# A change to a kernel

A Trainium2 kernel in raw Bass for eight cores. Each change is traced through the code before it is run; then its result is given, and at the end why.

## The inputs

From the reference program:

~~~python
kernel_name = 'mk_flamingo_gated_d1_seqx_r4_1bb2ea'
~~~

The reference program's inputs, by name, type and shape, before any split over the cores:

~~~text
x: float32 [4, 512, 256]
ctx_1024: float32 [4, 1601, 256]
g_xattn: float32 [1]
g_ffn: float32 [1]
L0_xattn_wq: float32 [256, 256]
L0_xattn_bq: float32 [256]
L0_xattn_wk: float32 [256, 256]
L0_xattn_bk: float32 [256]
L0_xattn_wv: float32 [256, 256]
L0_xattn_bv: float32 [256]
L0_xattn_wo: float32 [256, 256]
L0_xattn_bo: float32 [256]
L0_ffn_Wr: float32 [256, 8]
L0_ffn_br: float32 [8]
L0_ffn_W1: float32 [8, 256, 1024]
L0_ffn_b1: float32 [8, 1024]
L0_ffn_W2: float32 [8, 1024, 256]
L0_ffn_b2: float32 [8, 256]
~~~

## The kernel

This version passes the check below. Parts that the changes do not touch are left out, as marked.

~~~python
import concourse.bass as bass
from concourse import mybir
from contextlib import ExitStack
fp32 = mybir.dt.float32
f32r = mybir.dt.float32r
bf16 = mybir.dt.bfloat16
ALU = mybir.AluOpType
ACT = mybir.ActivationFunctionType
AX = mybir.AxisListType
NCORES = 8
H = 16
def flamingo_rows(nc, x, ctxT, wq, wk, wv, wo, cols, rows, Wr, W1, W2, b2, out):
    D = b2.shape[1]
    E = b2.shape[0]
    DK = D // H
    KT = D // 128
    ST = x.shape[1] // D
    S = 128 * ST
    F = W1.shape[2] // KT
    FT = F // 128
    T = ctxT.shape[1] // KT
    EPS = 1e-5
    THRESH = 1e-9
    TW = T + T % 2
    NCH = 4
    CHUNK = [0] + [TW - (NCH - 1 - c) * (TW // NCH // 2 * 2) for c in range(NCH)]
    CW = max(CHUNK[c + 1] - CHUNK[c] for c in range(NCH))
    HALF_AT = CHUNK[NCH // 2]
    TP = 128
    TN = -(-T // TP)
    KPARTS = (0, 0, 1)
    QPARTS = (0, 1, 0)
    NB = len(KPARTS)
    SLOTS = 4
    HR_ = DK * SLOTS
    MAX_HI, MAX_LO = NB, SLOTS + NB
    HG = 2
    NG = H // HG
    GP = 128 // (HG * DK)
    STRIP = 32
    VC = DK + 1
    PAR = 128 // (HG * STRIP)
    STEPS = -(-TN // PAR)
    PR = 4
    BK, BQ, BV, B1 = 0, KT, 2 * KT, 3 * KT
    NCOLS = 3 * KT + E * FT
    BO, BR, GX, GF = 0, D, D + E, D + E + 1
    NROWS = D + E + 2
    def tile_rows(n):
        return min(TP, T - n * TP)
    def step_tiles(step):
        return range(PAR * step, min(PAR * step + PAR, TN))
    def chunk(c):
        return slice(CHUNK[c], CHUNK[c + 1])
    def width(c):
        return CHUNK[c + 1] - CHUNK[c]
    def real_width(c):
        return min(CHUNK[c + 1], T) - CHUNK[c]
    with ExitStack() as es:
        def buf(stack, name, shape, dt=fp32):
            return stack.enter_context(nc.sbuf_tensor(name, shape, dt))
        sems = {}
        def S_(name):
            if name not in sems:
                sems[name] = es.enter_context(nc.semaphore(name))
            return sems[name]
        psum = es.enter_context(nc.psum_tensor("psum", [128, 8 * 512], fp32))
        bank = [psum[:, 512 * i:512 * i + 512] for i in range(8)]
        slot = [psum[:, 0:1024], psum[:, 1024:2048]]
        pv_acc = bank[7]
        fold = buf(es, "fold", [128, HG * STRIP])
        ident_r = buf(es, "ident_r", [128, 128], f32r)
        warm_bf = buf(es, "warm_bf", [128, 128], bf16)
        cols_c = buf(es, "cols_c", [128, NCOLS + 128])
        ident = cols_c[:, NCOLS:NCOLS + 128]
# ... lines 76 to 90 left out
        wr_lo = buf(es, "wr_lo", [128, KT, E], f32r)
        b2_sb = buf(es, "b2_sb", [E, D])
        v_sb = buf(es, "v_sb", [128, TN, H, VC])
        o_sb = buf(es, "o_sb", [128, S])
        a_st = buf(es, "a_st", [128, ST, D])
        aT_hi = buf(es, "aT_hi", [128, KT, S], f32r)
        aT_lo = buf(es, "aT_lo", [128, KT, S], f32r)
        mx2 = buf(es, "mx2", [128, 2, ST, HG, NCH])
        mx = buf(es, "mx", [128, ST, HG])
        mpad = buf(es, "mpad", [128, ST, HG, HR_], f32r)
        rec = buf(es, "rec", [128, ST, HG])
        xs, zz, z2, gate, mean, tau_k, root, size_r, half_c = [
            buf(es, n, [128, ST, E]) for n in ("xs", "zz", "z2", "gate", "mean", "tau_k", "root", "size_r", "half_c")]
        ranked = buf(es, "ranked", [128, ST, E])
        powers, sums, carry = [buf(es, n, [128, 2, ST, E]) for n in ("powers", "sums", "carry")]
        br_half = buf(es, "br_half", [128, E])
        tau, total = [buf(es, n, [128, ST, 1]) for n in ("tau", "total")]
        gT = buf(es, "gT", [E, S])
        early = ExitStack()
        ctx_raw = buf(early, "ctx_raw", [128, KT * TW])
        cT_hi = buf(early, "cT_hi", [128, KT, TW], f32r)
# ... lines 112 to 126 left out
        NKEEP = 1
        HR = 4
        att = ExitStack()
        k_st = buf(att, "k_st", [128, NG, TW], f32r)
        q_st = buf(att, "q_st", [128, NG, S], f32r)
        prob = [buf(att, f"prob{i}", [128, PAR, HG, S]) for i in range(PR)]
        att.close()
        w1.append([buf(es, "w1_hi1", [128, KT, F], f32r), buf(es, "w1_lo1", [128, KT, F], f32r)])
        w2.append([buf(es, "w2_hi1", [128, FT, D], f32r), buf(es, "w2_lo1", [128, FT, D], f32r)])
# ... lines 136 to 139 left out
        JOBS = [("x",), ("k", 0, 0), ("k", 1, 0), ("q",), ("k", 0, 1), ("v", 0), ("v", 1), ("k", 0, 2), ("k", 0, 3),
                ("k", 1, 1), ("k", 1, 2), ("k", 1, 3), ("v", 2), ("v", 3), ("v", 4), ("v", 5), ("v", 6)]
        NJ = len(JOBS)
        RING = 4
        job_at = {job: i for i, job in enumerate(JOBS)}
        LOWS = [job for job in JOBS if job[0] != "v"]
        low_at = {job: i for i, job in enumerate(LOWS)}
        def wait_low(eng, job):
            eng.wait_ge(S_("low_made"), low_at[job] + 1)
        def stack_k(eng, g, first, end, done):
            m, hp = divmod(g, GP)
            eng.wait_ge(S_("rows_set"), g + 2)
            for j in range(NB):
                eng.dma_start(k_st[j:128:SLOTS, g, CHUNK[first]:CHUNK[end]].bitcast(fp32),
                              kp[KPARTS[j]][hp:128:GP, m, CHUNK[first]:CHUNK[end]].bitcast(fp32))\
                   .then_inc(S_(done), 16)
        def stack_q(eng, m):
            eng.wait_ge(S_("rows_set"), 1)
            for j in range(NB):
                eng.dma_start(q_st[j:128:SLOTS, GP * m:GP * m + GP, :].bitcast(fp32),
                              qp[QPARTS[j]][:, m, :].bitcast(fp32))\
                   .then_inc(S_(f"q_in{m}"), 16)
        def wait_k(eng, g, c):
            eng.wait_ge(S_(f"k_in0_{c}" if g == 0 else f"k_in{g}"), 16 * NB)
        def wait_q(eng, m):
            eng.wait_ge(S_(f"q_in{m}"), 16 * NB)
        def ring_bank(job):
            return bank[4 + job_at[job] % RING]
        UNITS = ST * NCH
        LEAD, TURN_AFTER = 4, 2
        def units(g, first, end):
            order = [(st, c) for c in range(NCH) for st in range(ST)]
            return [("unit", g, *u, i) for i, u in enumerate(order)][first:end] if g < NG else []
        def with_turn(g, more):
            return more + units(g + 1, 0, TURN_AFTER) + [("turn", g)] + units(g + 1, TURN_AFTER, LEAD)
        PRO = with_turn(0, units(0, 0, UNITS))
        ITEM_PLAN = ((1, 1), (0, 1), (0, 0), (1, 0), (1, 1), (1, 0), (1, 1))
        NORM_AT, TURNED_AT = 2, 5
        GK = NG // KT
        def group_items(g):
            queue = with_turn(g + 1, units(g + 1, LEAD, UNITS)) if g + 1 < NG else []
            steps = []
            for first, second in ITEM_PLAN:
                steps.append((queue[:first], queue[first:first + second]))
                queue = queue[first + second:]
            assert not queue
            if g:
                steps[NORM_AT][0].insert(0, ("output", g - 1))
                if g % GK == 0:
                    steps[TURNED_AT][1].append(("attn", g // GK - 1))
            return steps
        ITEMS = [group_items(g) for g in range(NG)]
        THROUGH = PRO + [item for steps in ITEMS for first, second in steps for item in first + second] \
            + [("output", NG - 1), ("attn", KT - 1)]
        pos_of = {item: i for i, item in enumerate(THROUGH)}
        LAST_OUTPUT = pos_of["output", NG - 1]
        def slot_of(item):
            return slot[0] if pos_of[item] >= LAST_OUTPUT else slot[pos_of[item] % 2]
        def score_bank(gs, h):
            return bank[4 + (HG * gs + h) % 3]
        def slot_needs(item):
            p = pos_of[item]
            return p if p >= LAST_OUTPUT else p - 1
        def raw_chunk(c):
            return ctx_raw[:, KT * CHUNK[c]:KT * CHUNK[c + 1]].rearrange("p (k t) -> p k t", k=KT)
        def ctx_lo(eng, c):
            eng.wait_ge(S_(f"c_hi{c}"), 1)
            eng.tensor_tensor(cT_lo[:, :, chunk(c)], raw_chunk(c), cT_hi[:, :, chunk(c)].bitcast(fp32),
                              ALU.subtract).then_inc(S_(f"c_lo{c}"), 1)
        SPLIT_STEPS = 2
        def split_maxima(eng):
            return [
                lambda: eng.tensor_copy(mpad[:, :, :, MAX_HI], mx[:, :, :]),
                lambda: eng.tensor_tensor(mpad[:, :, :, MAX_LO], mx[:, :, :], mpad[:, :, :, MAX_HI].bitcast(fp32),
                                          ALU.subtract)]
        LAG_V = 1
        PV_AFTER = [[gs - LAG_V] if gs >= LAG_V else [] for gs in range(NG * STEPS)]
        PIECES = 8
        LO_PIECES = 4
        W_FIRST = 2
        LO_FIRST = NG - LO_PIECES
        NH = E * FT
        LAG = 3
        WARM_START, WARM_KEYS, WARM_TURN, WARM_NORM, WARM_SPLIT = 80, 6, 7, 32, 4
        ROUTE_AT = 5
        GATE_STEPS = 22
        ROOT_STEP = 11
        GATES_AT = 18
        ADD_AT = {max(GATES_AT + 5 + e, 0 if e < NKEEP else (e + 1) * FT + LAG + 1): e for e in range(E - 1)}
        def expert_out(e, i):
            return bank[(3, 1)[i]][:, 0:D] if e == E - 1 else bank[2 + e % 2][:, D * i:D * i + D]
        def hi_piece(e, q):
            dst = (w1 if q < PIECES // 2 else w2)[e % 2][0]
            src = (w1_raw if q < PIECES // 2 else w2_raw)[e % 2]
            n = KT * F // (PIECES // 2)
            o = q % (PIECES // 2) * n
            return [t.rearrange("p a b -> p (a b)")[:, o:o + n] for t in (dst, src)]
        def lo_part(e, q):
            dst, raw = hi_piece(e, q)
            n = KT * F // (PIECES // 2)
            o = q % (PIECES // 2) * n
            lo = (w1 if q < PIECES // 2 else w2)[e % 2][1].rearrange("p a b -> p (a b)")[:, o:o + n]
            return lo, raw, dst
        def wait_lo(eng, e, second):
            if e == 0:
                eng.wait_ge(S_("we_lo_first"), LO_PIECES if second else LO_PIECES // 2)
            else:
                eng.wait_ge(S_("we_lo"), (e - 1) * PIECES + (PIECES if second else PIECES // 2))
        def lo_piece(e, q):
            i = 0 if q < LO_PIECES // 2 else 1
            n = KT * F // (LO_PIECES // 2)
            o = q % (LO_PIECES // 2) * n
            return [t.rearrange("p a b -> p (a b)")[:, o:o + n]
                    for t in ((w1, w2)[i][e % 2][1], (w1_raw, w2_raw)[i][e % 2], (w1, w2)[i][e % 2][0])]
        with nc.Block() as block:
            @block.sync
            def _(eng):
                def load_chunk(c):
                    eng.dma_start(raw_chunk(c)[:, :, 0:real_width(c)],
                                  ctxT[:, KT * CHUNK[c]:KT * (CHUNK[c] + real_width(c))]
                                  .rearrange("p (k t) -> p k t", k=KT)).then_inc(S_(f"ctx_in{c}"), 16)
                def load_w(n, w):
                    eng.dma_start(w_raw[n][:, :, :].rearrange("p k n -> p (k n)"), w)\
                       .then_inc(S_(f"w{n}_in"), 16)
# ... lines 264 to 285 left out
                def first_k(c, parts):
                    for j in parts:
                        eng.dma_start(k_st[j:128:SLOTS, 0, chunk(c)].bitcast(fp32),
                                      kp[KPARTS[j]][0:128:GP, 0, chunk(c)].bitcast(fp32))\
                           .then_inc(S_(f"k_in0_{c}"), 16)
                def first_k_hi(c):
                    eng.wait_ge(S_("proj_read"), job_at["k", 0, c] + 1)
                    first_k(c, [j for j in range(NB) if KPARTS[j] == 0])
                def first_k_lo(c):
                    wait_low(eng, ("k", 0, c))
                    first_k(c, [j for j in range(NB) if KPARTS[j] == 1])
# ... lines 297 to 324 left out
            def _(eng):
# ... lines 326 to 335 left out
                def set_rows(g):
                    eng.memset(k_st[:, g, :].bitcast(fp32), -1.0).then_inc(S_("rows_set"), 1)
# ... lines 338 to 340 left out
                def inverse_deviation(n):
                    eng.wait_ge(S_("var_made"), n + 1)
                    eng.tensor_tensor(rstd[:, :], vpe[:, :], neg_half[:, :], ALU.pow).then_inc(S_("rstd_made"), 1)
                def weight_lo(n):
                    eng.wait_ge(S_(f"w{n}_hi"), 1)
                    eng.tensor_tensor(w_lo[n][:, :, :], w_raw[n][:, :, :], w_hi[n][:, :, :].bitcast(fp32),
                                      ALU.subtract).then_inc(S_(f"w{n}_split"), 1)
                inverse_deviation(0)
                weight_lo("v")
                ctx_lo(eng, 3)
                set_rows(1)
                eng.wait_ge(S_("cols_in"), 16)
                eng.tensor_copy(ident_r[:, :], ident[:, :]).then_inc(S_("ident_made"), 1)
                eng.tensor_tensor(fold[:, :], ident[:, 0:HG * STRIP], ident[:, HG * STRIP:128], ALU.add)\
                   .then_inc(S_("ident_made"), 1)
                for g in range(2, NG):
                    set_rows(g)
                weight_lo("o")
                def expert_lo(e, q):
                    dst, raw, hi = lo_piece(e, q)
                    eng.wait_ge(S_("we_hi"), e * PIECES + (q + 1) * PIECES // LO_PIECES)
                    eng.tensor_tensor(dst, raw, hi.bitcast(fp32), ALU.subtract).then_inc(S_("we_lo_first"), 1)
                for g in range(1, NG):
                    eng.wait_ge(S_("mx_made"), g + 1)
# ... lines 365 to 374 left out
            def _(eng):
                def weight_hi(n):
                    eng.wait_ge(S_(f"w{n}_in"), 16)
                    eng.activation(w_hi[n][:, :, :], w_raw[n][:, :, :], ACT.Copy).then_inc(S_(f"w{n}_hi"), 1)
                def ctx_hi(c):
                    eng.wait_ge(S_(f"ctx_in{c}"), 16)
                    eng.activation(cT_hi[:, :, chunk(c)], raw_chunk(c), ACT.Copy).then_inc(S_(f"c_hi{c}"), 1)
# ... lines 382 to 424 left out
                eng.activation(tg[:, :], rows_b[:, GX:GX + 2], ACT.Tanh).then_inc(S_("tanh_made"), 1)
                eng.activation(wr_hi[:, :, :], wr_raw[:, :, :], ACT.Copy).then_inc(S_("wr_hi"), 1)
                for n in range(2, 7):
                    evacuate(("v", n))
                def expert_hi(e, q):
                    dst, raw = hi_piece(e, q)
                    eng.wait_ge(S_(f"w{1 if q < PIECES // 2 else 2}_in{e % 2}"), (e // 2 + 1) * 16)
                    if e >= 2:
                        eng.wait_ge(S_("h_made" if q < PIECES // 2 else "y_made"), (e - 1) * FT)
                    eng.activation(dst, raw, ACT.Copy).then_inc(S_("we_hi"), 1)
                def copy_output(g):
                    eng.wait_ge(S_("pv_step"), (g + 1) * STEPS)
                    if g:
                        eng.wait_ge(S_("slot_made"), pos_of["output", g - 1] + 1)
                    eng.activation(o_sb[:, :], pv_acc[:, 0:S], ACT.Copy).then_inc(S_("o_copied"), 1)
                def attn_hi(k):
                    eng.wait_ge(S_("slot_made"), pos_of["attn", k] + 1)
                    eng.activation(aT_hi[:, k, :], slot_of(("attn", k))[:, 0:S], ACT.Identity,
                                   bias=cols_c[:, BV + k:BV + k + 1]).then_inc(S_("attn_hi"), 1)
                piece = 0
                for g in range(NG):
                    for step in range(STEPS):
                        gs = g * STEPS + step
                        eng.wait_ge(S_("scores_made"), gs + 1)
                        tiles = step_tiles(step)
                        r = tile_rows(tiles[0])
                        for h in range(HG):
                            eng.activation(prob[gs % PR][0:r, 0:len(tiles), h, :],
                                           score_bank(gs, h)[0:r, 0:S * len(tiles)]
                                           .rearrange("p (n s) -> p n s", s=S), ACT.Exp, scale=float(DK) ** -0.5)\
                               .then_inc(S_("exp_made"), 1)
                        for item in ITEMS[g][step][1]:
                            if item[0] == "attn":
                                attn_hi(item[1])
                        if g and step == LAG_V - 1:
                            copy_output(g - 1)
                        if g >= W_FIRST and step % 2 == 0 and piece < PIECES:
                            expert_hi(0, piece)
                            piece += 1
                copy_output(NG - 1)
                attn_hi(KT - 1)
                for k in range(KT):
                    eng.wait_ge(S_("y_turned"), k + 1)
                    eng.activation(xT_hi[:, k, :], bank[k][:, 0:S], ACT.Copy).then_inc(S_("y_hi"), 1)
                def keep(e):
                    eng.wait_ge(S_("y_made"), (e + 1) * FT)
                    eng.activation(y_keep[e][:, :, :].rearrange("p i d -> p (i d)"), bank[2 + e % 2], ACT.Copy)\
                       .then_inc(S_("y_kept"), 1)
# ... lines 473 to 489 left out
            def _(eng):
# ... lines 491 to 500 left out
                def normalise(n):
                    eng.wait_ge(S_("rstd_made"), n + 1)
                    for i in range(ST):
                        eng.tensor_scalar(xn[:, i, :], x_sb[:, i, :], mv[:, i, 0:1], rstd[:, i:i + 1],
                                          ALU.subtract, ALU.mult).then_inc(S_("xn_made"), 1)
# ... lines 506 to 523 left out
                def ctx_hi(c):
                    eng.wait_ge(S_(f"ctx_in{c}"), 16)
                    if c == NCH - 1:
                        eng.wait_ge(S_("pad_made"), 1)
                    eng.tensor_copy(cT_hi[:, :, chunk(c)], raw_chunk(c)).then_inc(S_(f"c_hi{c}"), 1)
# ... lines 529 to 547 left out
                def prepare_routes():
                    eng.wait_ge(S_("tanh_made"), 1)
                    eng.wait_ge(S_("wr_hi"), 1)
                    eng.tensor_tensor(wr_lo[:, :, :], wr_raw[:, :, :], wr_hi[:, :, :].bitcast(fp32), ALU.subtract)\
                       .then_inc(S_("wr_split"), 1)
                    eng.tensor_scalar(br_half[:, :], rows_b[:, BR:BR + E], 0.5, None, ALU.mult)\
                       .then_inc(S_("br_halved"), 1)
                def maximum(g, st, c, u):
                    item = ("unit", g, st, c, u)
                    eng.wait_ge(S_("slot_made"), pos_of[item] + 1)
                    if u == 0 and g >= 2:
                        eng.wait_ge(S_("mx_made"), g - 1)
                    eng.tensor_reduce(mx2[:, g % 2, st, :, c],
                                      slot_of(item).rearrange("p (h t) -> p h t", h=HG)[:, :, 0:real_width(c)],
                                      AX.X, ALU.max).then_inc(S_("slot_read"), 1)
                    if u == UNITS - 1:
                        eng.wait_ge(S_("slot_read"), pos_of[item] + 1)
                        if g > 1:
                            eng.wait_ge(S_("late_m_step"), (g - 1) * SPLIT_STEPS)
                        eng.tensor_reduce(mx[:, :, :], mx2[:, g % 2, :, :, :], AX.X, ALU.max).then_inc(S_("mx_made"), 1)
                    if g == 0 and u == UNITS - 1:
                        eng.wait_ge(S_("mx_made"), 1)
                        eng.wait_ge(S_("mpad_zero"), 1)
                        for i, step in enumerate(split_maxima(eng)):
                            step().then_inc(S_("m_step"), 1)
                            if i + 1 < SPLIT_STEPS:
                                eng.wait_ge(S_("m_step"), i + 1)
                def maxima_in(g):
                    item = ("turn", g)
                    eng.wait_ge(S_("slot_made"), pos_of[item] + 1)
                    eng.tensor_tensor(q_st[:, g, :], slot_of(item)[:, 0:S], q_st[:, g, :].bitcast(fp32), ALU.add)\
                       .then_inc(S_("slot_read"), 1)
                    if g == 0:
                        prepare_routes()
                def divide(g):
                    item = ("output", g)
                    eng.wait_ge(S_("slot_made"), pos_of[item] + 1)
                    turned = slot_of(item)[:, 0:ST * HG * STRIP].rearrange("p (i h c) -> p i h c", i=ST, h=HG)
                    eng.reciprocal(rec[:, :, :], turned[:, :, :, DK]).then_inc(S_("rec_made"), 1)
                    eng.wait_ge(S_("rec_made"), g + 1)
                    eng.tensor_tensor(
                        a_st[:, :, g * HG * DK:(g + 1) * HG * DK].rearrange("p i (h c) -> p i h c", h=HG),
                        turned[:, :, :, 0:DK],
                        rec[:, :, :].rearrange("p i (h a) -> p i h a", a=1).broadcast_to([128, ST, HG, DK]),
                        ALU.mult).then_inc(S_("slot_read"), 1)
                def attn_lo(k):
                    item = ("attn", k)
                    eng.wait_ge(S_("attn_hi"), k + 1)
                    eng.scalar_tensor_tensor(aT_lo[:, k, :], slot_of(item)[:, 0:S], cols_c[:, BV + k:BV + k + 1],
                                             aT_hi[:, k, :].bitcast(fp32), ALU.add, ALU.subtract)\
                       .then_inc(S_("slot_read"), 1)
                def maximum_at(g, u):
                    maximum(*units(g, u, u + 1)[0][1:])
                maximum_at(0, 0)
# ... lines 602 to 615 left out
                maxima_in(0)
                for u in range(TURN_AFTER, LEAD):
                    maximum_at(1, u)
                READ = dict(unit=maximum, turn=maxima_in, output=divide, attn=attn_lo)
                for kind, *more in THROUGH[len(PRO):]:
                    if (kind, *more) == ("output", NG - 1):
                        eng.scalar_tensor_tensor(
                            xn[:, :, :], rows_b[:, BO:BO + D].rearrange("p (a d) -> p a d", a=1)
                            .broadcast_to([128, ST, D]), tg[:, 0:1], x_sb[:, :, :], ALU.mult, ALU.add)\
# ... lines 625 to 638 left out
                def expert_lo(e, q):
                    dst, raw, hi = lo_part(e, q)
                    eng.wait_ge(S_("we_hi"), e * PIECES + q + 1)
                    eng.tensor_tensor(dst, raw, hi.bitcast(fp32), ALU.subtract).then_inc(S_("we_lo"), 1)
# ... lines 643 to 744 left out
                def gates_on(j):
                    if j >= ROUTE_AT:
                        next(gates_in_steps, None)
                def copy_gates():
                    eng.wait_ge(S_("gates_turned"), 1)
                    eng.tensor_copy(gT[:, :], bank[1][0:E, 0:S]).then_inc(S_("gT_made"), 1)
                def bias_rows():
                    eng.wait_ge(S_("bias_made"), 1)
                    eng.tensor_tensor(x_sb[:, :, :].rearrange("p i d -> p (i d)"),
                                      x_sb[:, :, :].rearrange("p i d -> p (i d)"), bank[0], ALU.add)\
                       .then_inc(S_("x_added"), ST)
                def add_expert(e, i, src):
                    eng.wait_ge(S_("x_added"), ST * e + i + 1)
                    op = eng.scalar_tensor_tensor(x_sb[:, i, :], src, gate[:, i, e:e + 1], x_sb[:, i, :],
                                                  ALU.mult, ALU.add)
                    op.then_inc(S_("x_added"), 1)
                def add_kept(e):
                    eng.wait_ge(S_("y_kept"), e + 1)
                    for i in range(ST):
                        add_expert(e, i, y_keep[e][:, i, :])
                def add_rows(e):
                    eng.wait_ge(S_("y_made"), (e + 1) * FT)
                    for i in range(ST):
                        add_expert(e, i, expert_out(e, i))
# ... lines 769 to 787 left out
            def _(eng):
                def stay_warm(n, dst, rows):
                    for _ in range(n):
                        last = eng.matmul(dst[:, 0:rows.shape[1]], rows[:, 0:128], rows, start=True, stop=True)
                    return last
                def three(out_ap, lhs, rhs, clear=True):
                    n = 0
                    for k in range(KT):
                        for a, c in ((0, 0), (0, 1), (1, 0)):
                            op = eng.matmul(out_ap, lhs(a, k), rhs(c, k), start=(n == 0 and clear),
                                            stop=(n == 3 * KT - 1), skip_group_check=True)
                            n += 1
                    return op
# ... lines 801 to 840 left out
                def wait_slot(item):
                    if slot_needs(item) > 0:
                        eng.wait_ge(S_("slot_read"), slot_needs(item))
                def max_unit(g, st, c, u):
                    item = ("unit", g, st, c, u)
                    if u == 0:
                        wait_q(eng, g // GP)
                    if u == 0 or g == 0 and st == 0:
                        wait_k(eng, g, c)
                    wait_slot(item)
                    for h in range(HG):
                        rows = slice(HR_ * h, HR_ * h + HR_)
                        last = eng.matmul(slot_of(item)[:, 512 * h:512 * h + width(c)],
                                          q_st[rows, g, 128 * st:128 * st + 128], k_st[rows, g, chunk(c)],
                                          start=True, stop=True)
                    last.then_inc(S_("slot_made"), 1)
                def turn_max(g):
                    item = ("turn", g)
                    eng.wait_ge(S_("ident_made"), 2)
                    if g == 0:
                        eng.wait_ge(S_("m_step"), SPLIT_STEPS)
                    else:
                        eng.wait_ge(S_("late_m_step"), g * SPLIT_STEPS)
                    wait_slot(item)
                    for i in range(ST):
                        last = eng.matmul(slot_of(item)[:, 128 * i:128 * i + 128],
                                          mpad[:, i, :, :].rearrange("p h r -> p (h r)"), ident_r[:, :],
                                          start=True, stop=True)
                    last.then_inc(S_("slot_made"), 1)
                def turn_output(g):
                    item = ("output", g)
                    eng.wait_ge(S_("o_copied"), g + 1)
                    wait_slot(item)
                    w = HG * STRIP
                    for i in range(ST):
                        last = eng.matmul(slot_of(item)[:, w * i:w * i + w], o_sb[:, 128 * i:128 * i + 128],
                                          fold[:, :], start=True, stop=True)
                    last.then_inc(S_("slot_made"), 1)
                def turn_attn(k):
                    item = ("attn", k)
                    eng.wait_ge(S_("slot_read"), pos_of["output", GK * k + GK - 1] + 1)
                    wait_slot(item)
                    for i in range(ST):
                        last = eng.transpose(slot_of(item)[:, 128 * i:128 * i + 128],
                                             a_st[:, i, 128 * k:128 * k + 128], ident[:, :])
                    last.then_inc(S_("slot_made"), 1)
                MAKE = dict(unit=max_unit, turn=turn_max, output=turn_output, attn=turn_attn)
                eng.wait_ge(S_("warm_set"), 1)
                stay_warm(WARM_START, bank[0], warm_bf[:, :])
                def unit_at(g, u):
                    max_unit(*units(g, u, u + 1)[0][1:])
# ... lines 892 to 938 left out
                def scores(gs):
                    g, step = divmod(gs, STEPS)
                    if gs:
                        eng.wait_ge(S_("exp_made"), HG * gs - 1)
                    for t, n in enumerate(step_tiles(step)):
                        for h in range(HG):
                            rows = slice(HR_ * h, HR_ * h + HR_)
                            last = eng.matmul(score_bank(gs, h)[0:tile_rows(n), S * t:S * t + S],
                                              k_st[rows, g, n * TP:n * TP + tile_rows(n)], q_st[rows, g, :],
                                              start=(t == 0), stop=True, skip_group_check=True)
                    last.then_inc(S_("scores_made"), 1)
                def weigh_v(gs):
                    g, step = divmod(gs, STEPS)
                    if step == 0 and g:
                        eng.wait_ge(S_("o_copied"), g)
                    eng.wait_ge(S_("exp_made"), HG * (gs + 1))
                    for n in step_tiles(step):
                        for h in range(HG):
                            o = STRIP * (HG * (n % PAR) + h)
                            last = eng.matmul(pv_acc[o:o + VC, 0:S], v_sb[0:tile_rows(n), n, g * HG + h, :],
                                              prob[gs % PR][0:tile_rows(n), n % PAR, h, :],
                                              start=(n < PAR), stop=(n >= TN - PAR))
                    last.then_inc(S_("pv_step"), 1)
                def out_project(k):
                    eng.wait_ge(S_("attn_hi"), k + 1)
                    for a, c in ((0, 0), (0, 1), (1, 0)):
                        if a == 1:
                            eng.wait_ge(S_("slot_read"), pos_of["attn", k] + 1)
                        for i in range(ST):
                            last = eng.matmul(bank[2][:, D * i:D * i + D],
                                              (aT_hi, aT_lo)[a][:, k, 128 * i:128 * i + 128],
                                              (wo_hi, wo_lo)[c][:, k, :],
                                              start=(k == 0 and i == 0 and (a, c) == (0, 0)),
                                              stop=(k == KT - 1 and a == 1), skip_group_check=True)
                    return last
                eng.wait_ge(S_("proj_read"), NJ)
                for gs in range(NG * STEPS):
                    g, step = divmod(gs, STEPS)
                    if step == 0:
                        eng.wait_ge(S_("slot_read"), pos_of["turn", g] + 1)
                    scores(gs)
                    for item in ITEMS[g][step][0]:
                        MAKE[item[0]](*item[1:])
                    for done in PV_AFTER[gs]:
                        weigh_v(done)
                    for item in ITEMS[g][step][1]:
                        MAKE[item[0]](*item[1:])
                eng.wait_ge(S_("slot_read"), LAST_OUTPUT)
                eng.wait_ge(S_("wo_split"), 1)
                for gs in range(sum(PV_AFTER, [])[-1] + 1, NG * STEPS):
                    weigh_v(gs)
                warm_rows = wo_hi[:, 0, :]
                turn_output(NG - 1)
                for k in range(KT - 1):
                    out_project(k)
                turn_attn(KT - 1)
                stay_warm(WARM_TURN, bank[3], warm_rows)
                out_project(KT - 1).then_inc(S_("o_projected"), 1)
                stay_warm(WARM_NORM, bank[3], warm_rows)
# ... lines 998 to 1038 left out
                def route():
                    eng.wait_ge(S_("wr_split"), 1)
                    three(bank[0][0:E, 0:S], lambda a, k: (wr_hi, wr_lo)[a][:, k, :],
                          lambda a, k: (xT_hi, xT_lo)[a][:, k, :]).then_inc(S_("routed"), 1)
                def turn_logits():
                    eng.wait_ge(S_("logits_copied"), 1)
                    for i in range(ST):
                        last = eng.transpose(bank[1][:, E * i:E * i + E], gT[:, 128 * i:128 * i + 128],
                                             ident[0:E, 0:E])
                    last.then_inc(S_("logits_turned"), 1)
                def turn_gates():
                    eng.wait_ge(S_("gate_step"), GATE_STEPS)
                    for i in range(ST):
                        last = eng.transpose(bank[1][0:E, 128 * i:128 * i + 128], gate[:, i, :], ident[:, :])
                    last.then_inc(S_("gates_turned"), 1)
                def gated_bias():
                    eng.wait_ge(S_("gT_made"), 1)
                    for i in range(ST):
                        last = eng.matmul(bank[0][:, D * i:D * i + D], gT[:, 128 * i:128 * i + 128], b2_sb[:, :],
                                          start=(i == 0), stop=True, skip_group_check=True)
                    last.then_inc(S_("bias_made"), 1)
# ... lines 1060 to 1073 left out
def kernel(**inputs):
# ... lines 1075 to 1079 left out
    B, S, D = x.shape
    E, F = a["L0_ffn_b1"].shape
    DK = D // H
    PAIRS = 128 // DK // 2
    per_batch = NCORES // B
    rows_of = S // per_batch
    def across_heads(w):
        lead = w.shape[:-1]
        return np.moveaxis(w.reshape(*lead, D // 128, PAIRS, 2, DK), -3, -1).reshape(*lead, D)
    def by_partition(w):
        lead, (rows, n) = w.shape[:-2], w.shape[-2:]
        return np.moveaxis(w.reshape(*lead, rows // 128, 128, n), -3, -2).reshape(*lead, 128, rows // 128 * n)
    def by_chunk(c):
        n = c.shape[1]
        w = (n + n % 2) // 4 // 2 * 2
        first = n + n % 2 - 3 * w
        edges = [0, first, first + w, first + 2 * w, n]
        return np.concatenate([by_partition(c[:, i:j]) for i, j in zip(edges, edges[1:])], axis=1)
    def columns(v):
        return v.reshape(-1, 128).T
# ... lines 1100 to 1111 left out
    for core in range(NCORES):
# ... lines 1113 to 1117 left out
    args = {name[3:]: nc.dram_tensor(name, value.shape, mybir.dt.from_np(value.dtype), kind="ExternalInput").ap()
            for name, value in maps[0].items()}
    out = nc.dram_tensor("out", (rows_of, D), fp32, kind="ExternalOutput").ap()
# ... lines 1121 to 1125 left out
~~~

## The check

Each version is built for the chip and then run in the instruction-level simulator with its race detector on. The run must end, and the outputs must be finite and agree with the reference within bounds. A version can fail by a data race, a semaphore race, a deadlock, NaN or inf, wrong values, a read of memory that it has not written, or a refusal by the build. The simulator fills memory that was never written with NaN and refuses most reads of bytes that still belong to an earlier tile. The race detector takes semaphore waits and drains, with what follows from them, as order. Queue order serves between TensorE's matmuls and transposes, except in the row-tile case below; on another engine it does not order a compute instruction's write after an earlier compute instruction's read, whatever the distance. It also counts as data races, when nothing orders them, two engines on one PSUM bank and 32-partition quadrant, reads included; two matmuls from different row tiles of one tiling mode into one bank and quadrant; and two Pool instructions in which different Q7 cores both read or both write the same 16 partitions, the cores being counted from each operand's start partition. A wait on an engine's compute instruction covers its earlier compute instructions. Most reads of SBUF or PSUM bytes last written under another tensor's name are refused, padding included.

## Change 1, to the kernel above

~~~diff
--- before.py
+++ after.py
@@ -68,7 +68,8 @@
         bank = [psum[:, 512 * i:512 * i + 512] for i in range(8)]
         slot = [psum[:, 0:1024], psum[:, 1024:2048]]
         pv_acc = bank[7]
-        fold = buf(es, "fold", [128, HG * STRIP])
+        fold_v = buf(es, "fold_v", [128, HG, DK])
+        fold_sum = buf(es, "fold_sum", [128, HG, DK])
         ident_r = buf(es, "ident_r", [128, 128], f32r)
         warm_bf = buf(es, "warm_bf", [128, 128], bf16)
         cols_c = buf(es, "cols_c", [128, NCOLS + 128])
@@ -91,21 +92,20 @@
         wr_lo = buf(es, "wr_lo", [128, KT, E], f32r)
         b2_sb = buf(es, "b2_sb", [E, D])
         v_sb = buf(es, "v_sb", [128, TN, H, VC])
-        o_sb = buf(es, "o_sb", [128, S])
-        a_st = buf(es, "a_st", [128, ST, D])
         aT_hi = buf(es, "aT_hi", [128, KT, S], f32r)
         aT_lo = buf(es, "aT_lo", [128, KT, S], f32r)
         mx2 = buf(es, "mx2", [128, 2, ST, HG, NCH])
         mx = buf(es, "mx", [128, ST, HG])
         mpad = buf(es, "mpad", [128, ST, HG, HR_], f32r)
-        rec = buf(es, "rec", [128, ST, HG])
+        rec = buf(es, "rec", [128, S])
+        divided = buf(es, "divided", [128, S])
         xs, zz, z2, gate, mean, tau_k, root, size_r, half_c = [
             buf(es, n, [128, ST, E]) for n in ("xs", "zz", "z2", "gate", "mean", "tau_k", "root", "size_r", "half_c")]
         ranked = buf(es, "ranked", [128, ST, E])
         powers, sums, carry = [buf(es, n, [128, 2, ST, E]) for n in ("powers", "sums", "carry")]
         br_half = buf(es, "br_half", [128, E])
         tau, total = [buf(es, n, [128, ST, 1]) for n in ("tau", "total")]
-        gT = buf(es, "gT", [E, S])
+        gT = rec[0:E, :]
         early = ExitStack()
         ctx_raw = buf(early, "ctx_raw", [128, KT * TW])
         cT_hi = buf(early, "cT_hi", [128, KT, TW], f32r)
@@ -129,6 +129,8 @@
         att = ExitStack()
         k_st = buf(att, "k_st", [128, NG, TW], f32r)
         q_st = buf(att, "q_st", [128, NG, S], f32r)
+        NO = NG - 1
+        o_sb = buf(att, "o_sb", [128, NO, S])
         prob = [buf(att, f"prob{i}", [128, PAR, HG, S]) for i in range(PR)]
         att.close()
         w1.append([buf(es, "w1_hi1", [128, KT, F], f32r), buf(es, "w1_lo1", [128, KT, F], f32r)])
@@ -173,33 +175,45 @@
         def with_turn(g, more):
             return more + units(g + 1, 0, TURN_AFTER) + [("turn", g)] + units(g + 1, TURN_AFTER, LEAD)
         PRO = with_turn(0, units(0, 0, UNITS))
-        ITEM_PLAN = ((1, 1), (0, 1), (0, 0), (1, 0), (1, 1), (1, 0), (1, 1))
-        NORM_AT, TURNED_AT = 2, 5
+        ITEM_PLAN = ((1, 0), (1, 0), (1, 1), (0, 1), (1, 0), (1, 1), (1, 0))
+        FOLD_AT = (1, 3)
+        QUARTER = S // GP
         GK = NG // KT
         def group_items(g):
-            queue = with_turn(g + 1, units(g + 1, LEAD, UNITS)) if g + 1 < NG else []
+            queue = units(g + 1, LEAD, UNITS) + (units(g + 2, 0, TURN_AFTER) or [None] * TURN_AFTER) \
+                + [("turn", g + 1)] + units(g + 2, TURN_AFTER, LEAD) if g + 1 < NG else []
             steps = []
             for first, second in ITEM_PLAN:
-                steps.append((queue[:first], queue[first:first + second]))
-                queue = queue[first + second:]
+                here, queue = queue[:first + second], queue[first + second:]
+                steps.append(([item for item in here[:first] if item], [item for item in here[first:] if item]))
             assert not queue
-            if g:
-                steps[NORM_AT][0].insert(0, ("output", g - 1))
-                if g % GK == 0:
-                    steps[TURNED_AT][1].append(("attn", g // GK - 1))
+            if g == NG - 1:
+                for k in range(KT):
+                    steps[FOLD_AT[k]][0].append(("fold", k))
             return steps
         ITEMS = [group_items(g) for g in range(NG)]
         THROUGH = PRO + [item for steps in ITEMS for first, second in steps for item in first + second] \
-            + [("output", NG - 1), ("attn", KT - 1)]
+            + [("last", NG - 1)]
         pos_of = {item: i for i, item in enumerate(THROUGH)}
-        LAST_OUTPUT = pos_of["output", NG - 1]
+        LAST_FOLD = pos_of["last", NG - 1]
+        def folded(k):
+            return range(GK * k, min(GK * k + GK, NG - 1))
+        FIRST_FOLD = pos_of["fold", 0]
         def slot_of(item):
-            return slot[0] if pos_of[item] >= LAST_OUTPUT else slot[pos_of[item] % 2]
+            return slot[pos_of[item] % 2]
+        def slot_needs(item):
+            return pos_of[item] - 1
+        def sums_and_values(item, w):
+            own = bank[item[1]] if item[0] == "fold" else bank[0]
+            return own[:, 0:w], own[:, 256:256 + w]
+        LAST_BANKS = [4 + (HG * (NG - 1) * STEPS + i) % 3 for i in range(3)]
+        LAST_BANKS.insert(1, 3)
         def score_bank(gs, h):
+            if gs >= (NG - 1) * STEPS:
+                return bank[LAST_BANKS[(HG * (gs - (NG - 1) * STEPS) + h) % 4]]
             return bank[4 + (HG * gs + h) % 3]
-        def slot_needs(item):
-            p = pos_of[item]
-            return p if p >= LAST_OUTPUT else p - 1
+        def exps_before(gs):
+            return HG * (gs - 1) if gs > (NG - 1) * STEPS else HG * gs - 1
         def raw_chunk(c):
             return ctx_raw[:, KT * CHUNK[c]:KT * CHUNK[c + 1]].rearrange("p (k t) -> p k t", k=KT)
         def ctx_lo(eng, c):
@@ -216,11 +230,11 @@
         PV_AFTER = [[gs - LAG_V] if gs >= LAG_V else [] for gs in range(NG * STEPS)]
         PIECES = 8
         LO_PIECES = 4
-        W_FIRST = 2
+        W_FIRST, W_STEPS = 2, (2, 5)
         LO_FIRST = NG - LO_PIECES
         NH = E * FT
         LAG = 3
-        WARM_START, WARM_KEYS, WARM_TURN, WARM_NORM, WARM_SPLIT = 80, 6, 7, 32, 4
+        WARM_START, WARM_KEYS, WARM_COPY, WARM_TURN, WARM_NORM, WARM_SPLIT = 80, 6, 2, 8, 32, 4
         ROUTE_AT = 5
         GATE_STEPS = 22
         ROOT_STEP = 11
@@ -351,7 +365,12 @@
                 set_rows(1)
                 eng.wait_ge(S_("cols_in"), 16)
                 eng.tensor_copy(ident_r[:, :], ident[:, :]).then_inc(S_("ident_made"), 1)
-                eng.tensor_tensor(fold[:, :], ident[:, 0:HG * STRIP], ident[:, HG * STRIP:128], ALU.add)\
+                of_tile = [ident[:, HG * STRIP * n:HG * STRIP * (n + 1)].rearrange("p (h c) -> p h c", h=HG)
+                           for n in range(PAR)]
+                eng.tensor_tensor(fold_v[:, :, :], of_tile[0][:, :, 0:DK], of_tile[1][:, :, 0:DK], ALU.add)\
+                   .then_inc(S_("ident_made"), 1)
+                eng.tensor_tensor(fold_sum[:, :, :], of_tile[0][:, :, DK:VC].broadcast_to([128, HG, DK]),
+                                  of_tile[1][:, :, DK:VC].broadcast_to([128, HG, DK]), ALU.add)\
                    .then_inc(S_("ident_made"), 1)
                 for g in range(2, NG):
                     set_rows(g)
@@ -434,13 +453,9 @@
                     eng.activation(dst, raw, ACT.Copy).then_inc(S_("we_hi"), 1)
                 def copy_output(g):
                     eng.wait_ge(S_("pv_step"), (g + 1) * STEPS)
-                    if g:
-                        eng.wait_ge(S_("slot_made"), pos_of["output", g - 1] + 1)
-                    eng.activation(o_sb[:, :], pv_acc[:, 0:S], ACT.Copy).then_inc(S_("o_copied"), 1)
-                def attn_hi(k):
-                    eng.wait_ge(S_("slot_made"), pos_of["attn", k] + 1)
-                    eng.activation(aT_hi[:, k, :], slot_of(("attn", k))[:, 0:S], ACT.Identity,
-                                   bias=cols_c[:, BV + k:BV + k + 1]).then_inc(S_("attn_hi"), 1)
+                    if g >= NO:
+                        eng.wait_ge(S_("slot_made"), pos_of["fold", (g - NO) // GK] + 1)
+                    eng.activation(o_sb[:, g % NO, :], pv_acc[:, 0:S], ACT.Copy).then_inc(S_("o_copied"), 1)
                 piece = 0
                 for g in range(NG):
                     for step in range(STEPS):
@@ -453,16 +468,12 @@
                                            score_bank(gs, h)[0:r, 0:S * len(tiles)]
                                            .rearrange("p (n s) -> p n s", s=S), ACT.Exp, scale=float(DK) ** -0.5)\
                                .then_inc(S_("exp_made"), 1)
-                        for item in ITEMS[g][step][1]:
-                            if item[0] == "attn":
-                                attn_hi(item[1])
                         if g and step == LAG_V - 1:
                             copy_output(g - 1)
-                        if g >= W_FIRST and step % 2 == 0 and piece < PIECES:
+                        if g >= W_FIRST and step in W_STEPS and piece < PIECES:
                             expert_hi(0, piece)
                             piece += 1
                 copy_output(NG - 1)
-                attn_hi(KT - 1)
                 for k in range(KT):
                     eng.wait_ge(S_("y_turned"), k + 1)
                     eng.activation(xT_hi[:, k, :], bank[k][:, 0:S], ACT.Copy).then_inc(S_("y_hi"), 1)
@@ -579,23 +590,45 @@
                        .then_inc(S_("slot_read"), 1)
                     if g == 0:
                         prepare_routes()
-                def divide(g):
-                    item = ("output", g)
+                def parts_of_attn(k, rows):
+                    eng.tensor_scalar(aT_hi[rows, k, :], divided[rows, :], cols_c[rows, BV + k:BV + k + 1], None, ALU.add)\
+                       .then_inc(S_("attn_hi"), 1)
+                def low_of_attn(k, rows):
+                    eng.scalar_tensor_tensor(aT_lo[rows, k, :], divided[rows, :], cols_c[rows, BV + k:BV + k + 1],
+                                             aT_hi[rows, k, :].bitcast(fp32), ALU.add, ALU.subtract)\
+                       .then_inc(S_("slot_read"), 1)
+                def divide(k):
+                    item = ("fold", k)
+                    rows = slice(0, HG * DK * len(folded(k)))
+                    eng.wait_ge(S_("sums_made"), k + 1)
+                    sums, values = sums_and_values(item, S)
+                    eng.reciprocal(rec[rows, :], sums[rows, :]).then_inc(S_("rec_made"), 1)
+                    eng.wait_ge(S_("rec_made"), k + 1)
                     eng.wait_ge(S_("slot_made"), pos_of[item] + 1)
-                    turned = slot_of(item)[:, 0:ST * HG * STRIP].rearrange("p (i h c) -> p i h c", i=ST, h=HG)
-                    eng.reciprocal(rec[:, :, :], turned[:, :, :, DK]).then_inc(S_("rec_made"), 1)
-                    eng.wait_ge(S_("rec_made"), g + 1)
-                    eng.tensor_tensor(
-                        a_st[:, :, g * HG * DK:(g + 1) * HG * DK].rearrange("p i (h c) -> p i h c", h=HG),
-                        turned[:, :, :, 0:DK],
-                        rec[:, :, :].rearrange("p i (h a) -> p i h a", a=1).broadcast_to([128, ST, HG, DK]),
-                        ALU.mult).then_inc(S_("slot_read"), 1)
-                def attn_lo(k):
-                    item = ("attn", k)
+                    eng.tensor_tensor(divided[rows, :], values[rows, :], rec[rows, :], ALU.mult)\
+                       .then_inc(S_("o_divided"), 1)
+                    eng.wait_ge(S_("o_divided"), k + 1)
+                    parts_of_attn(k, rows)
                     eng.wait_ge(S_("attn_hi"), k + 1)
-                    eng.scalar_tensor_tensor(aT_lo[:, k, :], slot_of(item)[:, 0:S], cols_c[:, BV + k:BV + k + 1],
-                                             aT_hi[:, k, :].bitcast(fp32), ALU.add, ALU.subtract)\
-                       .then_inc(S_("slot_read"), 1)
+                    low_of_attn(k, rows)
+                def divide_last(g):
+                    item = ("last", g)
+                    w = HG * DK
+                    rows = slice(w * (g % GK), w * (g % GK) + w)
+                    eng.wait_ge(S_("sums_made"), KT + 1)
+                    sums, values = sums_and_values(item, QUARTER)
+                    eng.reciprocal(rec[:, 0:QUARTER], sums).then_inc(S_("rec_made"), 1)
+                    eng.wait_ge(S_("rec_made"), KT + 1)
+                    eng.wait_ge(S_("slot_made"), pos_of[item] + 1)
+                    for n in range(GP):
+                        of = slice(w * n, w * n + w)
+                        eng.tensor_tensor(divided[rows, QUARTER * n:QUARTER * n + QUARTER],
+                                          values[of, :], rec[of, 0:QUARTER], ALU.mult)\
+                           .then_inc(S_("o_divided"), 1)
+                    eng.wait_ge(S_("o_divided"), KT + GP)
+                    parts_of_attn(KT - 1, rows)
+                    eng.wait_ge(S_("attn_hi"), KT + 1)
+                    low_of_attn(KT - 1, rows)
                 def maximum_at(g, u):
                     maximum(*units(g, u, u + 1)[0][1:])
                 maximum_at(0, 0)
@@ -616,9 +649,9 @@
                 maxima_in(0)
                 for u in range(TURN_AFTER, LEAD):
                     maximum_at(1, u)
-                READ = dict(unit=maximum, turn=maxima_in, output=divide, attn=attn_lo)
+                READ = dict(unit=maximum, turn=maxima_in, fold=divide, last=divide_last)
                 for kind, *more in THROUGH[len(PRO):]:
-                    if (kind, *more) == ("output", NG - 1):
+                    if (kind, *more) == ("last", NG - 1):
                         eng.scalar_tensor_tensor(
                             xn[:, :, :], rows_b[:, BO:BO + D].rearrange("p (a d) -> p a d", a=1)
                             .broadcast_to([128, ST, D]), tg[:, 0:1], x_sb[:, :, :], ALU.mult, ALU.add)\
@@ -856,7 +889,7 @@
                     last.then_inc(S_("slot_made"), 1)
                 def turn_max(g):
                     item = ("turn", g)
-                    eng.wait_ge(S_("ident_made"), 2)
+                    eng.wait_ge(S_("ident_made"), 3)
                     if g == 0:
                         eng.wait_ge(S_("m_step"), SPLIT_STEPS)
                     else:
@@ -867,24 +900,32 @@
                                           mpad[:, i, :, :].rearrange("p h r -> p (h r)"), ident_r[:, :],
                                           start=True, stop=True)
                     last.then_inc(S_("slot_made"), 1)
-                def turn_output(g):
-                    item = ("output", g)
+                def fold_output(k):
+                    item = ("fold", k)
+                    sums, values = sums_and_values(item, S)
+                    eng.wait_ge(S_("slot_read"), FIRST_FOLD)
+                    for dst, fold, done in ((sums, fold_sum, S_("sums_made")), (values, fold_v, S_("slot_made"))):
+                        for n, g in enumerate(folded(k)):
+                            eng.wait_ge(S_("o_copied"), g + 1)
+                            w = HG * DK
+                            last = eng.matmul(dst[w * n:w * n + w, :],
+                                              fold[:, :, :].rearrange("p h c -> p (h c)"), o_sb[:, g % NO, :],
+                                              start=True, stop=True, skip_group_check=True)
+                        last.then_inc(done, 1)
+                def fold_last(g):
+                    item = ("last", g)
+                    sums, values = sums_and_values(item, QUARTER)
+                    eng.wait_ge(S_("slot_read"), FIRST_FOLD + 1)
                     eng.wait_ge(S_("o_copied"), g + 1)
-                    wait_slot(item)
-                    w = HG * STRIP
-                    for i in range(ST):
-                        last = eng.matmul(slot_of(item)[:, w * i:w * i + w], o_sb[:, 128 * i:128 * i + 128],
-                                          fold[:, :], start=True, stop=True)
-                    last.then_inc(S_("slot_made"), 1)
-                def turn_attn(k):
-                    item = ("attn", k)
-                    eng.wait_ge(S_("slot_read"), pos_of["output", GK * k + GK - 1] + 1)
-                    wait_slot(item)
-                    for i in range(ST):
-                        last = eng.transpose(slot_of(item)[:, 128 * i:128 * i + 128],
-                                             a_st[:, i, 128 * k:128 * k + 128], ident[:, :])
-                    last.then_inc(S_("slot_made"), 1)
-                MAKE = dict(unit=max_unit, turn=turn_max, output=turn_output, attn=turn_attn)
+                    for dst, fold, done in ((sums, fold_sum, S_("sums_made")), (values, fold_v, S_("slot_made"))):
+                        for n in range(GP):
+                            w = HG * DK
+                            last = eng.matmul(dst[w * n:w * n + w, :],
+                                              fold[:, :, :].rearrange("p h c -> p (h c)"),
+                                              o_sb[:, g % NO, QUARTER * n:QUARTER * n + QUARTER],
+                                              start=True, stop=True, skip_group_check=True)
+                        last.then_inc(done, 1)
+                MAKE = dict(unit=max_unit, turn=turn_max, fold=fold_output)
                 eng.wait_ge(S_("warm_set"), 1)
                 stay_warm(WARM_START, bank[0], warm_bf[:, :])
                 def unit_at(g, u):
@@ -939,7 +980,7 @@
                 def scores(gs):
                     g, step = divmod(gs, STEPS)
                     if gs:
-                        eng.wait_ge(S_("exp_made"), HG * gs - 1)
+                        eng.wait_ge(S_("exp_made"), exps_before(gs))
                     for t, n in enumerate(step_tiles(step)):
                         for h in range(HG):
                             rows = slice(HR_ * h, HR_ * h + HR_)
@@ -960,10 +1001,11 @@
                                               start=(n < PAR), stop=(n >= TN - PAR))
                     last.then_inc(S_("pv_step"), 1)
                 def out_project(k):
-                    eng.wait_ge(S_("attn_hi"), k + 1)
+                    whole = k < KT - 1
+                    eng.wait_ge(S_("attn_hi"), k + 1 if whole else KT + 1)
                     for a, c in ((0, 0), (0, 1), (1, 0)):
                         if a == 1:
-                            eng.wait_ge(S_("slot_read"), pos_of["attn", k] + 1)
+                            eng.wait_ge(S_("slot_read"), pos_of["fold", k] + 1 if whole else LAST_FOLD + 1)
                         for i in range(ST):
                             last = eng.matmul(bank[2][:, D * i:D * i + D],
                                               (aT_hi, aT_lo)[a][:, k, 128 * i:128 * i + 128],
@@ -983,15 +1025,14 @@
                         weigh_v(done)
                     for item in ITEMS[g][step][1]:
                         MAKE[item[0]](*item[1:])
-                eng.wait_ge(S_("slot_read"), LAST_OUTPUT)
                 eng.wait_ge(S_("wo_split"), 1)
                 for gs in range(sum(PV_AFTER, [])[-1] + 1, NG * STEPS):
                     weigh_v(gs)
                 warm_rows = wo_hi[:, 0, :]
-                turn_output(NG - 1)
+                stay_warm(WARM_COPY, bank[3], warm_rows)
+                fold_last(NG - 1)
                 for k in range(KT - 1):
                     out_project(k)
-                turn_attn(KT - 1)
                 stay_warm(WARM_TURN, bank[3], warm_rows)
                 out_project(KT - 1).then_inc(S_("o_projected"), 1)
                 stay_warm(WARM_NORM, bank[3], warm_rows)
~~~

### Trace

1. Diff, hunk by hunk.
 - `fold` becomes `fold_v` and `fold_sum`, each [128, HG, DK].
 - `o_sb` and `a_st` leave the long-lived stack; `rec` becomes [128, S]; `divided` is new; `gT` becomes `rec[0:E, :]`.
 - `o_sb` is now [128, NO, S] in `att`, between `q_st` and `prob`.
 - The plan changes: `ITEM_PLAN`, `FOLD_AT`, `QUARTER`, `group_items`, `THROUGH`, `slot_of`, `slot_needs`, `sums_and_values`, `LAST_BANKS`, `score_bank`, `exps_before`.
 - `W_STEPS` and the warm constants change.
 - The Pool engine builds two folds; `ident_made` reaches 3.
 - ScalarE: `copy_output` writes a slice of `o_sb`; `attn_hi` is removed.
 - VectorE: `divide` and `divide_last` replace `divide` and `attn_lo`; `sums_made` and `o_divided` are new semaphores.
 - TensorE: `fold_output` and `fold_last` replace `turn_output` and `turn_attn`; the waits of `scores` and `out_project` change.

2. Sizes. `bias_rows` adds one 512-wide bank to ST·D elements, and with DK = D/16 the printed plan fits D = 256, ST = 2, S = 256, KT = 2, DK = 16. Then HR_ = 64, NG = 8, GP = 4, PAR = 2, STEPS = 7, GK = 4, QUARTER = 64, UNITS = 8, NO = 7.

3. Does the plan consume every item? For g = 0..5 the queue has 4 + 2 + 1 + 2 = 9 entries, and `ITEM_PLAN` sums to 2·1 + 2 + 1 + 1 + 2 + 1 = 9. For g = 6 it has 4 + 2 `None` + 1 = 7. For g = 7 it is empty, and the folds are appended at steps 1 and 3. `assert not queue` holds each time. `PRO` has 13 items, so positions are 0..12, 13..66, 67..71, then fold 0 = 72, fold 1 = 73, last = 74. Turn 7 is at 71.

4. Are the PSUM banks free when reused? In group 7, `scores(49)` follows a wait for `slot_read` >= 72, so banks 0 to 3 have been read. `LAST_BANKS` starts from 98 % 3 = 2: [6, 4, 5], and after the insert [6, 3, 4, 5]. Step 49 uses banks 6 and 3; 50 uses 4 and 5; 51 uses 6 and 3. Bank 6 was last read by exponential number 96, and step 49 waits for 97. Step 50 needs the exponentials of step 48, numbers 97 and 98, and waits for 2·49 = 98. Step 51 waits for 100, which covers step 49. The last step, 55, uses 6 and 3, and `weigh_v(55)` waits for 112 before `stay_warm` writes bank 3. These counts agree.

5. Is `o_sb` overwritten too early? Groups 0..6 have own slices. Group 7 writes slice 0 after `slot_made` >= 73, which is the increment of fold 0's last values matmul. TensorE matmuls complete in program order, so the reads of slice 0 are over. Fold 1 reads groups 4, 5, 6 and waits for `o_copied` up to 7; that copy waits for `pv_step` 49, issued at gs = 49, before fold 1 at gs = 52. No cycle there.

6. Are the folds right in value? `of_tile[n]` takes identity columns 64n..64n+63 as h, c. `fold_v` picks rows 64n + 32h + c, which match `o = STRIP * (HG * (n % PAR) + h)`. `fold_sum` broadcasts column DK, the row of the sums. Output rows 32·(g % 4) + 16h + c match the former `a_st` columns within each 128-block. Fold 1 fills rows 0:96, and the last group fills 96:128 in four quarters of 64 columns. The arithmetic holds.

7. Which accesses share a bank in `fold_output`? `sums_and_values` gives `own[:, 0:w], own[:, 256:256 + w]`, both in one bank: bank 0 for fold 0, bank 1 for fold 1, bank 0 for last. TensorE runs the sums matmuls first and then the values matmuls. For fold 0 the sums matmuls write partitions 0:32, 32:64, 64:96, 96:128 of columns 0:256, the last incrementing `sums_made` to 1. The values matmuls then write the same four quadrants, columns 256:512, with only `eng.wait_ge(S_("o_copied"), g + 1)` in front, for g = 0..3, already satisfied.

8. What does VectorE do meanwhile? `divide(0)` waits `eng.wait_ge(S_("sums_made"), k + 1)` and then issues `eng.reciprocal(rec[rows, :], sums[rows, :])`, reading bank 0 in all four quadrants. Its wait for `slot_made` >= 73 comes only afterwards. Does anything put the values matmuls before that read? `slot_made` does, but is waited on too late. Does anything put the read before the matmuls? They would need a wait on `rec_made`, and TensorE has none in `fold_output`. The Trainium skill's PSUM page says that guarding must be by bank × quadrant and not by address, and that a TensorE write against a VectorE read at disjoint columns also collides. So the disjoint column halves do not separate them. The pair is unordered on every schedule, because `sums_made` is raised before the values matmuls.

9. Do the other folds repeat it? Fold 1: sums and values in bank 1, quadrants 0..2, the reciprocal after `sums_made` >= 2, no wait before the values matmuls. Last: bank 0, four quarters, the reciprocal after `sums_made` >= 3. The same pair is open three times.

10. Other semaphores. `slot_read` gains one per fold and one for last through `low_of_attn`, ending at 75; `out_project(0)` waits for 73 and `out_project(1)` for 75. `attn_hi` ends at 3 = KT + 1. `o_divided` goes 1, 2, then 6 = KT + GP. `fold_last` waits for `slot_read` >= 73, so bank 0's fold 0 contents are read. These waits can all be met.

11. Reuse of `rec` and `divided`. `divide(1)` rewrites `rec` after VectorE itself waited on `o_divided` >= 1, so the earlier read is over. It rewrites `divided` after waiting on `rec_made` >= 2, whose instruction follows `low_of_attn(0)`, so that read is covered. `gT` shares `rec`'s tensor name; it is filled with logits and gates only after routing, which lies behind `out_project(1)`, hence behind `slot_read` 75. No fault there.

12. Operand legality. `tensor_tensor` in `divide` has one PSUM input and one SBUF input, which the skill's limit of one PSUM tensor input allows. In `divide_last` the inputs start together at 32n and the output at partition 96.

13. Overlay. `o_sb` now lies in `att`, whose space is later given to `w1_hi1` and its neighbours. Some writes into that space are in left-out lines, so whether they reach `o_sb`, and their waits against `fold_last`'s read of it, cannot be settled. `att` grows by 7 × 1024 = 7168 bytes and the long-lived set shrinks; the total cannot be formed.

14. Weighing. The certain finding is the reciprocal's read of a bank while TensorE may be writing the values into the other half of it, first at fold 0 in group 7. No counted wait is unsatisfiable and the arithmetic is right, so no deadlock or wrong value precedes it in the printed lines. The overlay question is only possible and would also be ordering. The forecast is a PSUM bank conflict reported as a data race.

Verdict before the run: it fails with a data race (chance of passing: 5 in 100).

### Result

The version failed with a data race.

~~~text
PsumBankConflict: PSUM bank conflict (core 0): DVE READ(psum) and the earlier PE WRITE(psum) both use PSUM bank 0, partitions 0-31, and nothing orders them: the earlier instruction is PE instruction #749 and engine DVE is only synchronized with PE instructions through #748.
Prior Instruction I-2746 :  PE Matmult wait:S[o_copied]>=1 out=[dt.float32@psum_set+256:[[4096, 32], [1, 256]]] in=[dt.float32@o_sb_set:[[1792, 128], [1, 256]], dt.float32@fold_v_set:[[32, 128], [1, 32]]] start_tensor_calc=True stop_tensor_calc=True tile_size=(128, 32) tile_position=(0, 0) 
Current Instruction I-1173 : DVE Reciprocal wait:S[sums_made]>=1 out=[dt.float32@rec_set:[[256, 128], [1, 256]]] in=[dt.float32@psum_set:[[4096, 128], [1, 256]]]  update:S[rec_made]++1
~~~

## Trying a fix

Steps 7 to 9 found this fault. PE #749 is fold 0's first values matmul, at psum+256; the DVE Reciprocal reads bank 0 on `sums_made` >= 1, which covers only #748. Separate banks for sums and values cure all three folds and keep the early reciprocal, provided each fold waits for its predecessor's reads.

~~~diff
--- before.py
+++ after.py
@@ -205,6 +205,5 @@
             return pos_of[item] - 1
         def sums_and_values(item, w):
-            own = bank[item[1]] if item[0] == "fold" else bank[0]
-            return own[:, 0:w], own[:, 256:256 + w]
+            return bank[0][:, 0:w], bank[1][:, 0:w]
         LAST_BANKS = [4 + (HG * (NG - 1) * STEPS + i) % 3 for i in range(3)]
         LAST_BANKS.insert(1, 3)
@@ -904,5 +903,5 @@
                     item = ("fold", k)
                     sums, values = sums_and_values(item, S)
-                    eng.wait_ge(S_("slot_read"), FIRST_FOLD)
+                    eng.wait_ge(S_("slot_read"), FIRST_FOLD + k)
                     for dst, fold, done in ((sums, fold_sum, S_("sums_made")), (values, fold_v, S_("slot_made"))):
                         for n, g in enumerate(folded(k)):
@@ -916,5 +915,5 @@
                     item = ("last", g)
                     sums, values = sums_and_values(item, QUARTER)
-                    eng.wait_ge(S_("slot_read"), FIRST_FOLD + 1)
+                    eng.wait_ge(S_("slot_read"), FIRST_FOLD + KT)
                     eng.wait_ge(S_("o_copied"), g + 1)
                     for dst, fold, done in ((sums, fold_sum, S_("sums_made")), (values, fold_v, S_("slot_made"))):
~~~

The reciprocal reads bank 0 while the values go to bank 1. Both banks are reused only after `slot_read` 73 for fold 1 and 74 for the last fold; each count comes from an already issued fold, so no cycle arises. Scores use banks 3 to 6 and the projection bank 2. The main remaining risk is in the left-out lines, a possible write over `o_sb` or a later use of bank 1; a pass is more likely than not. Chance of passing: 83 in 100.

The patched version passed the check.

The pass confirms that separate banks, with the waits for 73 and 74, leave no pair open in the check; the patched version was not run on a chip. The patch cures the fault and keeps the early reciprocal. It gives up fold 1's overlap with `divide(0)`, and 73 also covers `low_of_attn(0)`, which reads no PSUM. Moving the `slot_made` wait before `eng.reciprocal` in `divide` and `divide_last` would serve too. The pass did not test the hunks one by one.

## Why change 1 failed

The deciding rule, in the message and the Trainium skill's PSUM page, is that engines must be kept apart by bank and quadrant, not by address. The replaced kernel's `divide` took its reciprocal after `slot_made`, with the item's matmuls complete.

A chip would be harmed too if the accesses overlap: that page measures colliding reads mostly returning wrong data. Not run there.

The trace in hindsight. The cause was reached. Steps 7 and 8 decided it. One remark is inexact: step 9 says that no wait stands before fold 1's values matmuls, but `fold_output` puts its `o_copied` waits there, and they order nothing against VectorE. Recounted: turn 7 at 71, folds at 72 and 73, last at 74; `LAST_BANKS` [6, 3, 4, 5]; `slot_read` ends at 75, in the patched version too; `o_sb` is 7 × 1024 = 7168 bytes. The failing run reported fold 0's pair only; the two further pairs of step 9 were not reported, but the patched version rearranges all three. Step 13's overlay and step 11's remark about logits in `gT` rested on left-out lines; the patched version keeps both, and its pass settles them for the check only.

To carry over. When a change lets VectorE start on the first part of a PSUM result before the rest is written, check that TensorE's remaining matmuls go to another bank or quadrant, or wait until VectorE's read is done, since separate columns of one bank give no protection.
